# A change to a kernel

A Trainium2 kernel in raw Bass. Each change is traced through the code before it is run; then its result is given, and at the end why.

## The inputs

The reference program's inputs, by name, type and shape:

~~~text
x: float32 [8, 512, 256]
ctx_1024: float32 [8, 512, 256]
L0_attn_w_qkv: float32 [256, 768]
L0_attn_w_proj: float32 [256, 256]
L0_xattn_Wq: float32 [256, 256]
L0_xattn_bq: float32 [256]
L0_xattn_Wk: float32 [256, 256]
L0_xattn_bk: float32 [256]
L0_xattn_Wv: float32 [256, 256]
L0_xattn_bv: float32 [256]
L0_xattn_Wo: float32 [256, 256]
L0_xattn_bo: float32 [256]
L0_ffn_wqkv: float32 [2, 256, 1536]
L0_ffn_q_scale: float32 [2, 64]
L0_ffn_k_scale: float32 [2, 64]
L0_ffn_wo: float32 [2, 512, 256]
L0_ffn_ln_g: float32 [2, 256]
L0_ffn_ln_b: float32 [2, 256]
L0_ffn_w1: float32 [2, 256, 1364]
L0_ffn_b1: float32 [2, 1364]
L0_ffn_w2: float32 [2, 682, 256]
L0_ffn_b2: float32 [2, 256]
~~~

## The kernel

This version passes the check below. Parts that the changes do not touch are left out, as marked.

~~~python
from contextlib import ExitStack
import numpy as np
import concourse.bass as bass
from concourse import mybir
F32 = mybir.dt.float32
F32R = mybir.dt.float32r
BF16 = mybir.dt.bfloat16
ALU = mybir.AluOpType
ACT = mybir.ActivationFunctionType
AX = mybir.AxisListType.X
P = 128
S = 512
D = 256
NB = 8
NV = 2 * NB
# ... lines 16 to 36 left out
CROSS_ORDER = (
    (0, "spread", (), 3), (0, "maxrows", (1,), 1), (0, "ot_out", (2,), 2), (1, "stack", (1,), 0), (1, "stats", (0,), 4), (2, "stats", (1,), 4),
    (2, "val", (0,), 0), (2, "ot", (3,), 2), (2, "ctx_lo", (0,), -1), (2, "val_out", (0,), 0), (2, "val", (1,), 0), (2, "val_out", (1,), 0),
    (2, "tr_hi", (0,), -1), (2, "tr", (0,), -1), (3, "tr", (1,), -1), (3, "heads_lo", (0, 0), -1), (3, "tr_hi", (1,), -1), (3, "ctx_lo", (1,), -1),
    (3, "tr_lo", (0,), -1), (3, "heads_out", (0, 0), -1), (3, "tr_lo", (1,), -1), (5, "out_hi", (0,), 3), (6, "bias1", (0, 0), -1),
    (6, "bias1_out", (0, 0), -1), (6, "heads_hi", (0, 0), -1), (6, "ctx_hi", (0,), -1), (6, "bias1", (0, 1), -1), (7, "bias1_out", (0, 1), -1),
    (8, "maxrows", (0,), 0), (9, "ctx_hi", (1,), -1), (10, "ot", (0,), 1), (10, "maxtr", (1,), 1), (10, "negmax", (1,), 1),
    (11, "heads_lo", (0, 1), -1), (13, "ot_out", (3,), 2), (13, "negmax_out", (1,), 1), (13, "out_hi", (1,), 3), (13, "ot_out", (0,), 1),
    (14, "heads_hi", (0, 1), -1), (14, "bias1_out", (1, 0), -1), (14, "bias1", (1, 0), -1), (14, "heads_lo", (1, 0), -1), (15, "sums", (), 2),
    (15, "heads_out", (0, 1), -1), (15, "heads_hi", (1, 0), -1), (16, "bias1", (1, 1), -1), (16, "bias1_out", (1, 1), -1),
    (16, "heads_out", (1, 0), -1), (17, "ot", (1,), 1), (18, "maxtr", (0,), 0), (18, "negmax", (0,), 0), (18, "inv", (), 2),
    (19, "collect", (0,), 2), (19, "out_lo", (0,), 3), (19, "out_lo", (1,), 3), (20, "add_bo", (), 2), (20, "negmax_out", (0,), 0),
    (21, "heads_lo", (1, 1), -1), (21, "load_ctx", (), -2), (22, "heads_hi", (1, 1), -1), (22, "collect", (1,), 2), (23, "rstd", (0,), 3),
    (23, "norm", (0,), 3), (23, "scale", (0,), 2), (24, "stack", (0,), -1), (25, "rstd", (1,), 3), (25, "norm", (1,), 3),
# ... lines 51 to 67 stand in the diff
                        at[min(slot + 11, 31)] += [("split_w", 1, 0), ("split_w", 1, 1)]
                    if vb == NB - 1 and (kind, part) == ("val", (1,)):
                        at[slot + 3].append(("load_w", 1, 2))
                        at[slot + 11].append(("split_w", 1, 2))
        if step == 2:
            at[10].append(("load_w", 1, 3))
# ... lines 74 to 79 stand in the diff
                both = [("score", b, g, k, half, i), ("amax", a, 4 * g + 2 * i + 1 - half, k)]
                out += [s for s in (both if half == 0 else both[::-1]) if 0 <= s[1] < NV]
            if half:
                n = 16 * b + 4 * g + k - 1
# ... lines 84 to 92 stand in the diff
    ("wrn", 0, -1), ("wqkt", 0, -1), ("wadd", 1, -1), ("wpt", 3, 1), ("wv", None, -1), ("wptc", 2, 1), ("wexp", 1, 0), ("wrecip", 0, 0),
    ("wqn", 0, -1), ("wmax", 2, 0), ("wqkl", 0, -1), ("wscore", 2, 0), ("wscale", 2, 1), ("wqkh", 0, -1), ("wscale", 3, 1), ("wscore", 3, 0),
    ("wrn", 1, -1), ("wmax", 3, 0), ("wqkl", 1, -1), ("wsum", 0, -2), ("wqkt", 1, -1), ("wptc", 3, 1), ("wsq", 0, -2), ("wqn", 1, -1), ("wpv", 0, 1),
    ("wqkh", 1, -1), ("wrot", 0, -2), ("wscale", 0, 0), ("wexp", 2, 0), ("chore_lo", None, 1), ("wrecip", 1, 0), ("wpv", 1, 1), ("wpt", 0, 0),
    ("wexp", 3, 0), ("wptc", 0, 0), ("wpt", 1, 0), ("chore", None, 0), ("woh", None, 1), ("wadd", 0, -2), ("wol", None, 1), ("wscale", 1, 0),
    ("wptc", 1, 0), ("wmax", 0, -1),
)
def window_stages(L, chores):
    out = [("wpad", L)]
    held = []
    first, last = min(k for _, _, k in WINDOW_ORDER), max(k for _, _, k in WINDOW_ORDER)
    for n in range(first, NU + last):
        if n == NU - 1:
# ... lines 106 to 113 stand in the diff
            elif kind == "chore":
                if chores:
                    held.append(chores.pop(0))
                    out += held[-1][0]
            elif kind == "chore_lo":
                if held:
                    out += held.pop(0)[1]
            elif 0 <= u < NU:
                out.append((kind, L, u) if part is None else (kind, L, u, part))
    for c in held:
        out += c[1]
    for c in chores:
        out += c[0] + c[1]
    return out + [("barrier",)]
def mlp_first(L):
    return [("mzero", L), ("mshift", L, 0), ("mshift", L, 1)]
def window_first(L):
    return [("wzero", L)] + [(kind, L, 0, half) for half in range(2) for kind in ("wtr", "wtrh", "wtrl")]
def mlp_stages(L, chores):
    out = [("mtr", L, 0, 0), ("mtr", L, 0, 1)]
    for b in range(NB + 1):
        if b == NB and L == 0:
            out += window_first(1)
        for c in range(6):
            if b < NB:
                out.append(("mup", L, b, c))
                if c == 3:
                    out.append(("mres", L, b))
            if b + 1 < NB and c == 0:
                out.append(("mstat", L, b + 1))
            if b + 1 < NB and c == 1:
                out.append(("mnorm", L, b + 1))
                if b + 2 < NB:
                    out.append(("mshift", L, b + 2))
            if b + 1 < NB and c in (2, 3):
                out.append(("mtr", L, b + 1, c - 2))
            if b >= 1 and c in (1, 2, 3, 4):
                out.append(("mdown", L, b - 1, c - 1))
            if chores and c % 2 and b >= 1:
# ... lines 153 to 162 stand in the diff
    out += mlp_stages(1, [])
    return out
def bank_turns(stages):
    turns, n, fills = {}, [0] * 8, [0] * 8
    ring = [0, 0]
    def use(key, bank, counted=1):
        n[bank] += 1
        fills[bank] += counted
# ... lines 171 to 177 stand in the diff
            use(s, ring[1] % 3)
            ring[1] += 1
        elif kind == "wtr":
            use(s, 2)
        elif kind == "wqk":
            use(s, a[2])
        elif kind == "wqkt":
            use(s, 2 - a[2])
        elif kind == "wval":
            use(s, 0)
        elif kind == "wscore":
            use(s, 4 + a[2] % 2)
        elif kind == "wpt":
# ... lines 191 to 215 left out
TURNS = bank_turns(STAGES)
SEMS = (
    [f"filled{k}" for k in range(8)] + [f"drained{k}" for k in range(8)] +
    ["ident", "minus_half", "ones_v", "ones", "ones_k", "zero3", "tab", "bq", "bvo", "barrier"] +
# ... lines 220 to 229 left out
def build(nc, t):
    with ExitStack() as ctx:
        sem = {n: ctx.enter_context(nc.semaphore("s_" + n)) for n in SEMS}
        PS = ctx.enter_context(nc.psum_tensor("PS", [P, 8, 512], F32))
        X = ctx.enter_context(nc.sbuf_tensor("X", [P, NB, 4, D], F32))
        ident = ctx.enter_context(nc.sbuf_tensor("ident", [P, P], F32))
        mhalf = ctx.enter_context(nc.sbuf_tensor("mhalf", [P, 16], F32))
        def aliases(*tensors):
            with ExitStack() as c:
                return [c.enter_context(nc.sbuf_tensor(*a)) for a in tensors]
        WQ0, WOF0 = aliases(("WQ0", [P, 2, 2, 1536], F32), ("WOF0", [P, 4, 2, D], F32))
# ... lines 241 to 284 stand in the diff
            kT = sb("kT", [P, 4, 2, S], F32R)
            V = sb("V", [P, 4, S], F32)
            SQ = sb("SQ", [P, 2, S], F32)
            RA = sb("RA", [P, 2, S], F32)
            RB = sb("RB", [P, 2, S], F32)
# ... lines 290 to 296 left out
        sb = lambda n, s, d: ctx.enter_context(nc.sbuf_tensor(n, s, d))
# ... lines 298 to 304 left out
        def filled(*stage):
            bank, _, n = TURNS[stage]
            return sem[f"filled{bank}"], n
        def drained(*stage):
            bank, n, _ = TURNS[stage]
            return sem[f"drained{bank}"], n
        def vacant(e, *stage):
            bank, n, _ = TURNS[stage]
# ... lines 313 to 329 left out
        def heads_written(e, vb, qk, tile):
            i = n_split(vb, qk, tile) - 1
            e.wait_ge(sem[f"heads{i % 3}"], 16 * (i // 3 + 1))
        barriers = {}
        def barrier(e):
            k = barriers[e] = barriers.get(e, 0) + 1
            e.drain().then_inc(sem["barrier"], 1)
            e.wait_ge(sem["barrier"], 5 * k)
# ... lines 338 to 345 left out
        def qkv_source(k):
            if k < 6:
                c, kc = divmod(k, 2)
                n = slice(512 * c, 512 * c + 512)
                return WQ[:, kc, 0, n], WQ[:, kc, 1, n], WQ0[:, kc, 1, n], lambda L: t["f_wqkv"][L, kc * P:(kc + 1) * P, n]
            kc = k - 6
            return WOF[:, kc, 0], WOF[:, kc, 1], WOF0[:, kc, 1], lambda L: t["f_wo"][L, kc * P:(kc + 1) * P, :]
# ... lines 353 to 359 left out
        def tensor(pe):
            def tr(vb, half):
# ... lines 362 to 365 left out
                else:
                    pe.wait_ge(sem["normed"], 2 * (vb - NB) + 2)
# ... lines 368 to 370 left out
                m.then_inc(fills("tr", vb, half), 1)
# ... lines 372 to 378 left out
            def rope(vb, qk, tile):
                pe.wait_ge(*drained("tr", vb, 0))
                pe.wait_ge(*drained("tr", vb, 1))
                weights_ready(0, qk)
                bank = vacant(pe, "rope", vb, qk, tile)
                project(vb, qk, tile, qk, bank).then_inc(fills("rope", vb, qk, tile), 1)
            def bias1(vb, qk, tile):
                if qk:
                    pe.wait_ge(sem["ctx_lo"], 2 * (vb - NB) + 2)
                else:
                    pe.wait_ge(*drained("tr", vb, 0))
                    pe.wait_ge(*drained("tr", vb, 1))
                weights_ready(1, qk)
                bank = vacant(pe, "bias1", vb, qk, tile)
                project(vb, qk, tile, qk, bank).then_inc(fills("bias1", vb, qk, tile), 1)
            def val(vb, half):
# ... lines 395 to 401 left out
                m.then_inc(fills("val", vb, half), 1)
            def fold():
# ... lines 404 to 409 left out
                m.then_inc(fills("fold"), 1)
            def amax(vb, h, qt):
# ... lines 412 to 414 left out
                pe.matmul(PS[:, bank, :], QS[rows, s, h // 2, qt * P:(qt + 1) * P], KS[rows, s, h // 2, :],
                          start=True, stop=True).then_inc(fills("amax", vb, h, qt), 1)
            def maxtr(vb, half):
# ... lines 418 to 421 left out
                m.then_inc(fills("maxtr", vb, half), 1)
            def score(vb, g, kt, half, i):
# ... lines 424 to 429 left out
                pe.matmul(PS[:, bank, :], KS[rows, s, pair, kt * P:(kt + 1) * P], QS[rows, s, pair, :],
                          start=True, stop=True).then_inc(fills("score", vb, g, kt, half, i), 1)
            def pv(vb, g, kt):
                if g == 0 and kt == 0:
# ... lines 434 to 436 left out
                    pe.wait_ge(*drained("val", vb, 0))
                    pe.wait_ge(*drained("val", vb, 1))
                for half in range(2):
                    for i in range(2):
                        pe.wait_ge(*drained("score", vb, g, kt, half, i))
                if kt == 0 and (vb or g):
                    pe.wait_ge(sem["ot"], 4 * vb + g)
# ... lines 444 to 446 left out
                m.then_inc(sem["pv"], 1)
            def proj(vb, half):
# ... lines 449 to 451 left out
                bank = vacant(pe, "proj", vb, half)
                for i in range(2):
                    tok = slice((2 * half + i) * P, (2 * half + i + 1) * P)
                    for kc in range(2):
                        m = terms(PS[:, bank, i * D:(i + 1) * D], (OCr[:, kc, 0, tok], OCr[:, kc, 1, tok]),
                                  (WO[:, cross, kc, 0], WO[:, cross, kc, 1]), pe, kc == 0, kc == 1)
                m.then_inc(fills("proj", vb, half), 1)
# ... lines 459 to 464 stand in the diff
                m.then_inc(fills("wtr", L, b, half), 1)
            def window_project(L, u, part, bank):
                b, i = divmod(u, 4)
                if i == 0:
# ... lines 469 to 473 left out
                for kc in range(2):
                    m = terms(PS[:, bank, :], [XT[:, b % 2, kc, k, i * P:(i + 1) * P] for k in range(2)],
                              [WQ[:, kc, k, part * S:(part + 1) * S] for k in range(2)], pe, kc == 0, kc == 1)
# ... lines 477 to 513 left out
                                         PB[:, u % 2, 2 * hp + h, j * P:(j + 1) * P], ident[:])
                m.then_inc(fills("wpt", L, u, hp), 1)
            def wpv(L, u, g):
                i = u % 4
                js = (0, 1) if i else (1,)
                pe.wait_ge(*drained("wval", L, u))
                if g == 0:
                    vacant(pe, "wo", L, u)
                for hp in (2 * g, 2 * g + 1):
                    pe.wait_ge(*drained("wpt", L, u, hp))
                    for j in js:
                        for h in range(2):
                            hh = 2 * hp + h
                            m = pe.matmul(PS[64 * h:64 * h + 64, 3, hp * P:(hp + 1) * P], V[:, i - 1 + j, hh * 64:hh * 64 + 64],
                                          PTB[:, hp, 2 * h + j], start=j == js[0], stop=j == 1)
                m.then_inc(sem["wpv"], 1)
            def wout(L, u):
# ... lines 531 to 534 left out
                for c in range(4):
                    m = terms(PS[:, 2, 0:D], [OTr[:, k, c] for k in range(2)], [WOF[:, c, k] for k in range(2)], pe, c == 0, c == 3)
# ... lines 537 to 567 left out
            does = dict(tr=tr, rope=rope, bias1=bias1, val=val, fold=fold, amax=amax, maxtr=maxtr, score=score, pv=pv, proj=proj, wtr=wtr, wqk=wqk, wval=wval, wqkt=wqkt, wscore=wscore, wpt=wpt, wpv=wpv,
                        wout=wout, mtr=mtr, mup=mup, mdown=mdown, barrier=lambda: barrier(pe))
# ... lines 570 to 572 left out
        def scalar(act):
            def split_w(kind, j):
                for kc in range(2):
                    raw, hi, _ = weight_source(kind, j, kc)
                    act.wait_ge(sem[f"w_in{2 * j + kc}"], 16 * (kind + 1))
                    act.copy(hi, raw).then_inc(sem["w_hi"], 1)
            def tr_hi(vb, half):
                act.wait_ge(*filled("tr", vb, half))
                if vb and half == 0:
                    act.wait_ge(*filled("val", vb - 1, 1))
                act.copy(xT[:, half, 0], PS[:, TURNS["tr", vb, half][0], :]).then_inc(sem["x_hi"], 1)
            def ctx_hi(vb, kc):
                act.wait_ge(sem["ctx_in"], 16 * (vb - NB + 1))
                act.wait_ge(*filled("bias1", vb, 0, 1))
                act.copy(xT[:, kc, 0], tab[:, kc]).then_inc(sem["x_hi"], 1)
            def rope_out(vb, qk, tile):
                act.wait_ge(*filled("rope", vb, qk, tile))
                if vb:
                    act.wait_ge(sem["heads_lo"], n_split(vb - 1, qk, tile))
                act.activation(TM[:, qk, 2 * tile], PS[:, TURNS["rope", vb, qk, tile][0], :], ACT.Copy, scale=1.0 if qk else 0.25).then_inc(
                    drains("rope", vb, qk, tile), 1)
            def bias1_out(vb, qk, tile):
                if vb == NB:
                    act.wait_ge(sem["bq"], 16)
                act.wait_ge(*filled("bias1", vb, qk, tile))
                act.wait_ge(sem["heads_lo"], n_split(vb - 1, qk, tile))
                act.activation(TM[:, qk, tile], PS[:, TURNS["bias1", vb, qk, tile][0], :], ACT.Identity,
                               bias=bq[:, 2 * qk + tile:2 * qk + tile + 1]).then_inc(drains("bias1", vb, qk, tile), 1)
            def heads_hi(vb, qk, tile):
# ... lines 602 to 604 left out
                else:
                    act.wait_ge(*drained("bias1", vb, qk, tile))
                if n > 3:
                    act.wait_ge(sem[f"heads{(n - 1) % 3}"], 16 * ((n - 1) // 3))
                act.copy(HL[:, (n - 1) % 3, 0], TM[:, qk, tile]).then_inc(sem["heads_hi"], 1)
            def val_out(vb, half):
                if vb == 0:
                    act.wait_ge(sem["ones_v"], 1)
                if vb >= 2 and half == 0:
                    act.wait_ge(sem["pv"], 16 * (vb - 1))
                act.wait_ge(*filled("val", vb, half))
# ... lines 616 to 618 left out
                m.then_inc(drains("val", vb, half), 1)
            def negmax(vb, half):
                act.wait_ge(*filled("maxtr", vb, half))
# ... lines 622 to 625 left out
                act.activation(NM[:], PS[0:16, TURNS["maxtr", vb, half][0], :], ACT.Copy, scale=-1.0).then_inc(drains("maxtr", vb, half), 1)
            def score(vb, g, kt, half, i):
                act.wait_ge(*filled("score", vb, g, kt, half, i))
                n = 16 * vb + 4 * g + kt
                if n >= 2 and half == 0 and i == 0:
                    act.wait_ge(sem["pv"], n - 1)
                act.activation(PT[:, kt % 2, 2 * i + half], PS[:, TURNS["score", vb, g, kt, half, i][0], :], ACT.Exp).then_inc(
                    drains("score", vb, g, kt, half, i), 1)
            def ot(vb, g):
                act.wait_ge(sem["pv"], 16 * vb + 4 * g + 4)
                if vb or g >= 2:
                    act.wait_ge(sem[f"ot_out{g % 2}"], 16 * (2 * vb + g // 2))
                act.copy(OT[:, g % 2], PS[:, 3, :]).then_inc(sem["ot"], 1)
            def out_hi(vb, tile):
                act.wait_ge(sem["oc_scaled"], 2 * vb + tile + 1)
                if vb and tile == 0:
# ... lines 642 to 650 stand in the diff
                act.copy(hi, raw).then_inc(sem["mlp_hi"], 1)
            def wtrh(L, b, half):
                act.wait_ge(*filled("wtr", L, b, half))
                if b >= 2:
                    act.wait_ge(*filled("wval", L, 4 * (b - 2) + 3))
                elif L:
                    act.wait_ge(*filled("mtr", 0, NB - 1, 1))
                act.copy(XT[:, b % 2, half, 0, half:half + S], PS[:, 2, :]).then_inc(sem["xt_hi"], 1)
# ... lines 659 to 663 left out
            def wv(L, u):
# ... lines 665 to 667 left out
                act.copy(V[:, u % 4], PS[:, 0, :]).then_inc(drains("wval", L, u), 1)
# ... lines 669 to 696 left out
            def wptc(L, u, hp):
# ... lines 698 to 705 left out
                act.copy(dst, src).then_inc(drains("wpt", L, u, hp), 1)
            def woh(L, u):
# ... lines 708 to 710 left out
                act.copy(OTr[:, 0], PS[:, 3, :].rearrange("p (c t) -> p c t", t=P)).then_inc(sem["o_hi"], 1)
            def mtr(L, b, half):
# ... lines 713 to 715 left out
                act.copy(HT[:, b % 2, half, 0], TT[:]).then_inc(sem["ht_hi"], 1)
            def mup(L, b, c):
                q, n = c % 2, P if c < 5 else 64
                turn = 6 * (NB * L + b) + c
                if c < 5:
                    act.wait_ge(*filled("gate", L, b, c))
                    gate, bias, done = PS[:, 2 * q + 1, :], cols[:, L, 5 + c:6 + c], drains("gate", L, b, c)
                else:
                    act.wait_ge(*filled("mup", L, b, c))
                    gate, bias, done = PS[64:P, 2 * q, :], cols[64:P, L, 10:11], sem["gate5"]
# ... lines 726 to 733 left out
                act.copy(UR[0:n, b % 2, c, 0], U[0:n, q]).then_inc(sem["u_hi"], 1)
            does = dict(split_w=split_w, tr_hi=tr_hi, ctx_hi=ctx_hi, rope_out=rope_out, bias1_out=bias1_out, heads_hi=heads_hi, val_out=val_out,
                        negmax=negmax, score=score, ot=ot, out_hi=out_hi, split_qkv=split_qkv, split_mlp=split_mlp, wtrh=wtrh, wsq=wsq, wv=wv, wqkh=wqkh,
                        wexp=wexp, wptc=wptc, woh=woh, mtr=mtr, mup=mup, barrier=lambda: barrier(act))
# ... lines 738 to 740 left out
        def vector(dve):
            def begin():
                dve.memset(f(NM[:]), 1.0).then_inc(sem["ones"], 1)
                dve.memset(PS[:, 3, :], 0.0).then_inc(sem["zero3"], 1)
            def split_w(kind, j):
                if kind == 0:
                    for kc in range(2):
                        raw, hi, lo = weight_source(kind, j, kc)
                        dve.wait_ge(sem["w_hi"], n_weight(kind, j, kc))
                        dve.tensor_tensor(lo, raw, f(hi), ALU.subtract).then_inc(sem["w_lo"], 1)
            def tr_lo(vb, half):
                bank = TURNS["tr", vb, half][0]
                dve.wait_ge(sem["x_hi"], n_xhi(vb, half))
                dve.tensor_tensor(xT[:, half, 1], PS[:, bank, :], f(xT[:, half, 0]), ALU.subtract).then_inc(drains("tr", vb, half), 1)
            def amax(vb, h, qt):
                dve.wait_ge(*filled("amax", vb, h, qt))
                c = 4 * (h % 2) + h % 8 // 2
                dve.tensor_reduce(MX[:, vb % 2, h // 8, qt, c:c + 1], PS[:, TURNS["amax", vb, h, qt][0], :], AX, ALU.max).then_inc(
                    drains("amax", vb, h, qt), 1)
            def fold():
                dve.wait_ge(*filled("fold"))
                dve.tensor_tensor(bb[:, 1], PS[:, TURNS["fold",][0], 0:D], bb[:, 1], ALU.add).then_inc(drains("fold"), 1)
            def inv(vb):
# ... lines 764 to 767 left out
            def res(vb, half):
                b = vb % NB
                xx = X[:, b, 2 * half:2 * half + 2]
                dve.wait_ge(*filled("proj", vb, half))
                if vb >= NB:
                    dve.wait_ge(sem["x_bo"], vb - NB + 1)
                dve.tensor_tensor(xx, PS[:, TURNS["proj", vb, half][0], :].rearrange("p (t d) -> p t d", t=2), xx, ALU.add).then_inc(
                    drains("proj", vb, half), 1)
            def stats(vb, half):
                n, T = 2 * vb + half, LNT[:, half]
                dve.wait_ge(*drained("proj", vb, half))
                for i in range(2):
                    dve.bn_stats(T[:, 6 * i:6 * i + 6], X[:, vb % NB, 2 * half + i]).then_inc(sem["stats"], 1)
                for i in range(2):
                    dve.wait_ge(sem["stats"], 2 * n + i + 1)
                    m = dve.bn_aggr(T[:, 32 + 2 * i:34 + 2 * i], T[:, 6 * i:6 * i + 6])
                m.then_inc(sem["mean_var"], 1)
            def norm_last(half):
                b, T = NB - 1, LNT[:, half]
                dve.wait_ge(sem["rstd"], 2 * NV - 1 + half)
# ... lines 788 to 790 left out
                m.then_inc(sem["normed_last"], 1)
            def window_consts():
                dve.wait_ge(sem["mask_in"], 16)
                for i in range(2):
                    dve.tensor_copy(mask[:, i], mk[:]).then_inc(sem["mask"], 1)
                dve.tensor_copy(identbf[:], ident[:]).then_inc(sem["mask"], 1)
            def rotations(L):
                dve.wait_ge(sem["rot_in"], 16 * (L + 1))
                if L == 0:
                    dve.wait_ge(sem["qks_in"], 16)
                for j in range(4):
                    dve.tensor_tensor(rot[:, j], rot[:, j], qks[:, L, j:j + 1, :].broadcast_to([P, 4, 64]), ALU.mult).then_inc(sem["rot"], 1)
# ... lines 803 to 813 stand in the diff
                hi, lo = (XT[:, b % 2, half, k, half:half + S] for k in range(2))
                dve.tensor_tensor(lo, PS[:, 2, :], f(hi), ALU.subtract).then_inc(drains("wtr", L, b, half), 1)
            def wrot(L, u, part):
                i = u % 4
                ps = PS[:, part, :].rearrange("p (h d) -> p h d", d=64)
                if u == 0:
                    dve.wait_ge(sem["rot"], 4 * L + 4)
# ... lines 821 to 823 left out
                dve.tensor_tensor(RA[:, part].rearrange("p (h d) -> p h d", d=64), ps,
                                  rot[:, 2 * part, i:i + 1, :].broadcast_to([P, 8, 64]), ALU.mult)
# ... lines 826 to 838 left out
            def wqkl(L, u, part):
# ... lines 840 to 844 left out
                else:
                    hi, lo = (kT[:, :, k, (u % 4) * P:(u % 4 + 1) * P] for k in range(2))
# ... lines 847 to 867 left out
            def wres(L, u):
# ... lines 869 to 872 left out
                dve.tensor_tensor(X[:, b, i], PS[:, 2, 0:D], X[:, b, i], ALU.add).then_inc(drains("wout", L, u), 1)
# ... lines 874 to 901 left out
            def mtr(L, b, half):
                bank, n = TURNS["mtr", L, b, half][0], 2 * (NB * L + b) + half
                if n == 0:
                    dve.wait_ge(sem["cols_in"], 16)
# ... lines 906 to 922 left out
            def mdown(L, b, i):
# ... lines 924 to 927 left out
                dve.tensor_tensor(X[:, b, i], PS[:, bank, 0:D], X[:, b, i], ALU.add).then_inc(drains("mdown", L, b, i), 1)
# ... lines 929 to 943 left out
            does = dict(begin=begin, split_w=split_w, tr_lo=tr_lo, amax=amax, fold=fold, inv=inv, res=res, stats=stats, norm_last=norm_last, window_consts=window_consts, rot=rotations, split_qkv=split_qkv, wzero=wzero,
                        wtrl=wtrl, wrot=wrot, wsum=wsum, wadd=wadd, wqkl=wqkl, wmax=wmax, wrecip=wrecip, wol=wol, wres=wres, mzero=mzero, mstat=mstat,
                        mnorm=mnorm, mtr=mtr, mup=mup, mdown=mdown, barrier=lambda: barrier(dve))
# ... lines 947 to 949 left out
        def gpsimd(pool):
            def begin():
                pool.memset(mhalf[:], -0.5).then_inc(sem["minus_half"], 1)
                pool.memset(VP[:], 1.0).then_inc(sem["ones_v"], 1)
            def split_w(kind, j):
                if kind == 1:
                    for kc in range(2):
                        raw, hi, lo = weight_source(kind, j, kc)
                        pool.wait_ge(sem["w_hi"], n_weight(kind, j, kc))
                        pool.tensor_tensor(lo, raw, f(hi), ALU.subtract).then_inc(sem["w_lo"], 1)
            def mix(vb, qk, tile):
                T = TM[:, qk]
                if vb == 0 and qk == 0 and tile == 0:
                    pool.wait_ge(sem["tab"], 16)
                pool.wait_ge(*drained("rope", vb, qk, tile))
# ... lines 965 to 974 left out
            def heads_lo(vb, qk, tile):
# ... lines 976 to 978 left out
                pool.tensor_tensor(HL[:, hb, 1], TM[:, qk, tile], f(HL[:, hb, 0]), ALU.subtract).then_inc(sem["heads_lo"], 1)
            def ctx_lo(vb, kc):
                pool.wait_ge(sem["x_hi"], n_xhi(vb, 2 + kc))
                pool.tensor_tensor(xT[:, kc, 1], tab[:, kc], f(xT[:, kc, 0]), ALU.subtract).then_inc(sem["ctx_lo"], 1)
            def maxrows(vb, half):
                src = MX[:, vb % 2, half]
                hi, lo = (MB[:, half, :, k] for k in range(2))
                for h, qt in last_maxima(vb, half):
                    pool.wait_ge(*drained("amax", vb, h, qt))
                if vb:
                    pool.wait_ge(*filled("maxtr", vb - 1, half))
                pool.tensor_copy(hi, src).then_inc(sem["max_parts"], 1)
                pool.wait_ge(sem["max_parts"], 2 * (2 * vb + half) + 1)
                pool.tensor_tensor(lo, src, f(hi), ALU.subtract).then_inc(sem["max_parts"], 1)
            def scale(vb, tile):
# ... lines 994 to 997 left out
            def out_lo(vb, tile):
                pool.wait_ge(sem["oc_hi"], 2 * vb + tile + 1)
                pool.tensor_tensor(OCr[:, tile, 1], OC[:, tile], f(OCr[:, tile, 0]), ALU.subtract).then_inc(sem["oc_lo"], 1)
            def rstd(vb, half):
# ... lines 1002 to 1008 left out
                pool.tensor_tensor(T[:, 48:50], T[:, 48:50], mhalf[:, 0:2], ALU.pow).then_inc(sem["rstd"], 1)
            def norm(vb, half):
                b, T = vb % NB, LNT[:, half]
                if vb < NV - 1:
                    pool.wait_ge(sem["rstd"], 2 * vb + half + 1)
# ... lines 1014 to 1016 left out
                    m.then_inc(sem["normed"], 1)
                if vb >= NB:
                    if vb < NV - 1:
                        pool.wait_ge(sem["normed"], 2 * vb + half + 1)
                    else:
                        pool.wait_ge(sem["normed_last"], half + 1)
                    pool.dma_start(t["x2s"][b, :, 2 * half:2 * half + 2, :], X[:, b, 2 * half:2 * half + 2]).then_inc(sem[f"x2_out{b}"], 16)
            def add_bo(vb):
                if vb == NB:
                    pool.wait_ge(*drained("fold"))
                pool.wait_ge(*filled("tr", vb, 1))
# ... lines 1028 to 1030 left out
            def split_qkv(L, k):
                if L:
                    hi, lo, raw, _ = qkv_source(k)
                    pool.wait_ge(sem["qkv_hi"], 10 + k + 1)
                    pool.tensor_tensor(lo, raw, f(hi), ALU.subtract).then_inc(sem["qkv_lo"], 1)
            def split_mlp_lo(L, k):
                hi, lo, raw, _ = mlp_source(k)
                pool.wait_ge(sem["mlp_hi"], 14 * L + k + 1)
                pool.tensor_tensor(lo, raw, f(hi), ALU.subtract).then_inc(sem["mlp_lo"], 1)
# ... lines 1040 to 1044 left out
                pool.tensor_tensor(RI[:, part], RI[:, part], mhalf[:, 0:8], ALU.pow).then_inc(sem["rnorm"], 1)
            def wqn(L, u, part):
                pool.wait_ge(sem["rnorm"], nth("wrn", L, u, part))
                pool.wait_ge(sem["roped"], nth("wadd", L, u, part))
# ... lines 1049 to 1054 stand in the diff
                h = slice(2 * hp, 2 * hp + 2)
                p = PB[:, u % 2, h, k0:]
                pool.wait_ge(sem["recip"], nth("wrecip", L, u, hp // 2))
                pool.tensor_tensor(p, p, RC[:, u % 2, h].unsqueeze(2).broadcast_to([P, 2, 256 - k0]), ALU.mult).then_inc(sem["p_scaled"], 1)
# ... lines 1059 to 1074 left out
            def mres(L, b):
                if L == 0 and b == 0:
                    pool.wait_ge(sem["b2_in"], 16)
# ... lines 1078 to 1100 left out
            does = dict(begin=begin, split_w=split_w, mix=mix, mix_sum=mix_sum, heads_lo=heads_lo, ctx_lo=ctx_lo, maxrows=maxrows, scale=scale,
                        out_lo=out_lo, rstd=rstd, norm=norm, add_bo=add_bo,
                        split_qkv=split_qkv, split_mlp_lo=split_mlp_lo, wpad=wpad, wrn=wrn, wqn=wqn, wscale=wscale, mstat=mstat, mtr=mtr, mup=mup, mres=mres, mdown=mdown,
                        barrier=lambda: barrier(pool))
# ... lines 1105 to 1107 left out
        def sync(sp):
            def load_x(b):
                sp.dma_start(X[:, b], t["x"][b].rearrange("(t p) d -> p t d", p=P)).then_inc(sem[f"x_in{b}"], 16)
            def begin():
                sp.dma_start(ident[:], t["c_ident"]).then_inc(sem["ident"], 16)
                load_x(0)
            def load_w(kind, j):
                if kind == 1 and j == 0:
                    sp.wait_ge(*filled("rope", NB - 1, 1, 1))
                if kind == 1 and j == 2:
                    sp.wait_ge(*filled("val", NB - 1, 1))
                for kc in range(2):
                    raw = weight_source(kind, j, kc)[0]
                    sp.dma_start(raw, t[f"{'sx'[kind]}_{'qkvo'[j]}"][kc * P:(kc + 1) * P, :]).then_inc(sem[f"w_in{2 * j + kc}"], 16)
            def loads():
                sp.dma_start(tab[:], t["c_tab"]).then_inc(sem["tab"], 16)
                sp.wait_ge(sem["ones"], 1)
                for s in range(2):
                    for r in (48, 112):
                        sp.dma_start(f(KS[r:r + 2, s]), f(NM[:])).then_inc(sem["ones_k"], 16)
                for b in range(1, NB):
                    load_x(b)
                sp.dma_start(bq[:], t["xbqk"]).then_inc(sem["bq"], 16)
                sp.dma_start(bb[:], t["xbvo"]).then_inc(sem["bvo"], 16)
            def load_ctx(vb):
# ... lines 1133 to 1137 left out
                sp.dma_start(tab[:], t["ctxT"][:, b * S:(b + 1) * S].rearrange("(k p) s -> p k s", p=P)).then_inc(sem["ctx_in"], 16)
# ... lines 1139 to 1148 left out
            def stack(vb, half):
# ... lines 1150 to 1153 left out
                if vb >= 2:
                    sp.wait_ge(*filled("score", vb - 2, 2 * half + 1, 3, 1, 1))
# ... lines 1156 to 1161 left out
            def negmax_out(vb, half):
                sp.wait_ge(*drained("maxtr", vb, half))
                if vb >= 2:
                    sp.wait_ge(*filled("score", vb - 2, 2 * half + 1, 3, 1, 1))
                for k in range(2):
                    sp.dma_start(f(QS[48 + k:P:64, vb % 2, 4 * half:4 * half + 4]), f(NM[8 * k:8 * k + 8])).then_inc(sem["negmax_in"], 16)
            def ot_out(vb, g):
                sp.wait_ge(sem["ot"], 4 * vb + g + 1)
# ... lines 1170 to 1172 left out
                sp.dma_start(t["od"][vb % 2, g * P:(g + 1) * P], OT[:, g % 2]).then_inc(sem[f"ot_out{g % 2}"], 16)
            def collect(vb, tile):
                for o in range(2):
                    sp.wait_ge(sem[f"ot_out{o}"], 16 * (2 * vb + tile + 1))
# ... lines 1177 to 1180 left out
            def sums(vb):
                for o in range(2):
                    sp.wait_ge(sem[f"ot_out{o}"], 16 * (2 * vb + 2))
# ... lines 1184 to 1187 left out
            def inv_out(vb):
# ... lines 1189 to 1192 left out
            def spread(vb):
                sp.wait_ge(sem["recip_out"], 16 * (vb + 1))
                if vb:
                    sp.wait_ge(sem["oc_scaled"], 2 * vb)
                v = t["rs"].rearrange("(h j) i -> h (j i)", j=8)
                for tile in range(2):
                    rows = v[8 * tile:8 * tile + 8].unsqueeze(1).broadcast_to([8, 16, S])
# ... lines 1200 to 1221 stand in the diff
                if b < 2:
                    sp.wait_ge(*filled("wval", L, NU - 1))
                else:
                    sp.wait_ge(sem["hn"], NB * L + b - 1)
                sp.dma_start(XS[1:P, s], X[0:P - 1, b, :, P:D]).then_inc(sem[f"xs_in{s}"], 16)
                sp.dma_start(XS[0:1, s, 1:4], X[P - 1:P, b, 0:3, P:D]).then_inc(sem[f"xs_in{s}"], 16)
            def mres(L, b):
                if L:
                    if b:
                        sp.wait_ge(sem["x_res"], NB + b)
                    sp.dma_start(Y[:], t["x2s"][b]).then_inc(sem["y_in"], 16)
# ... lines 1233 to 1239 stand in the diff
                    does[s[0]](*s[1:])
            sp.wait_ge(sem["out"], 16 * 2 * NB)
        block = ctx.enter_context(nc.Block())
        block.tensor(tensor)
# ... lines 1244 to 1247 left out
def constants():
    n = np.arange(S, dtype=np.float32)
    inv = (1.0 / np.power(np.float32(10000.0), np.arange(0, 16, 2, dtype=np.float32) / np.float32(16))).astype(np.float32)
    fr = n[:, None] * inv[None, :]
    sin, cos = np.sin(fr), np.cos(fr)
    tab = np.zeros((P, 2, S), np.float32)
    for r in range(P):
        tab[r, 0], tab[r, 1] = cos[:, r % 8], sin[:, r % 8]
    hi = np.arange(0, 64, 2, dtype=np.float32)
    inv = (np.float32(1.0) / np.power(np.float32(10000.0), hi / np.float32(64))).astype(np.float32)
    fr = n[:, None] * inv[None, :]
    base = (hi + np.float32(0.4 * 64)) / np.float32(1.4 * 64)
    scale = np.power(base[None, :], ((n - 256) / np.float32(64))[:, None]).astype(np.float32)
    cos, sin = np.cos(fr), np.sin(fr)
    rot = np.stack([np.concatenate(v, 1) for v in (
        (cos * scale * 8, cos * scale * 8), (-sin * scale * 8, sin * scale * 8),
        (cos / scale, cos / scale), (-sin / scale, sin / scale))]).astype(np.float32)
    rot = np.ascontiguousarray(rot.reshape(4, 4, P, 64).transpose(2, 0, 1, 3))
# ... lines 1266 to 1268 left out
def layout(inputs, NB=8):
# ... lines 1270 to 1299 left out
    cols = np.concatenate([hidden(i["L0_ffn_b1"]).reshape(2, 11, P), np.zeros((2, 1, P), np.float32), i["L0_ffn_ln_g"].reshape(2, 2, P), i["L0_ffn_ln_b"].reshape(2, 2, P)], 1)
# ... lines 1301 to 1318 left out
~~~

## The check

Each version is built for the chip and then run in the instruction-level simulator with its race detector on. The run must end, and the outputs must be finite and agree with the reference within bounds. A version can fail by a data race, a semaphore race, a deadlock, NaN or inf, wrong values, a read of memory that it has not written, or a refusal by the build. The simulator fills memory that was never written with NaN and refuses most reads of bytes that still belong to an earlier tile. The race detector takes semaphore waits and drains, with what follows from them, as order. Queue order serves between TensorE's matmuls and transposes, except in the row-tile case below; on another engine it does not order a compute instruction's write after an earlier compute instruction's read, whatever the distance. It also counts as data races, when nothing orders them, two engines on one PSUM bank and 32-partition quadrant, reads included; two matmuls from different row tiles of one tiling mode into one bank and quadrant; and two Pool instructions in which different Q7 cores both read or both write the same 16 partitions, the cores being counted from each operand's start partition. A wait on an engine's compute instruction covers its earlier compute instructions. Most reads of SBUF or PSUM bytes last written under another tensor's name are refused, padding included.

## Change 1, to the kernel above

~~~diff
--- before.py
+++ after.py
@@ -51,17 +51,40 @@
     (25, "heads_out", (1, 1), -1), (26, "proj", (0,), 3), (26, "res", (0,), 3), (26, "ot", (2,), 1), (27, "inv_out", (), 2), (28, "res", (1,), 3),
     (28, "proj", (1,), 3), (31, "scale", (1,), 2), (31, "ot_out", (1,), 1),
 )
+LAST_STEP = (
+    (0, "spread", (NV - 3,)), (0, "ot_out", (NV - 2, 2)), (0, "load_consts", ()), (0, "load_qkv", (0,)),
+    (2, "ot", (NV - 2, 3)), (3, "ot_out", (NV - 2, 3)), (3, "collect", (NV - 2, 0)), (3, "sums", (NV - 2,)), (3, "collect", (NV - 2, 1)),
+    (4, "out_hi", (NV - 3, 0)), (5, "out_lo", (NV - 3, 0)), (5, "out_hi", (NV - 3, 1)), (6, "out_lo", (NV - 3, 1)),
+    (6, "inv", (NV - 2,)), (7, "inv_out", (NV - 2,)), (8, "spread", (NV - 2,)),
+    (9, "proj", (NV - 3, 0)), (9, "res", (NV - 3, 0)), (9, "stats", (NV - 3, 0)), (9, "rstd", (NV - 3, 0)), (9, "norm", (NV - 3, 0)),
+    (10, "window_consts", ()), (10, "rot", (0,)), (11, "add_bo", (NV - 2,)),
+    (12, "proj", (NV - 3, 1)), (12, "res", (NV - 3, 1)), (12, "stats", (NV - 3, 1)), (12, "rstd", (NV - 3, 1)), (12, "norm", (NV - 3, 1)),
+    (13, "scale", (NV - 2, 0)), (13, "out_hi", (NV - 2, 0)), (13, "scale", (NV - 2, 1)), (14, "out_hi", (NV - 2, 1)),
+    (14, "out_lo", (NV - 2, 0)), (15, "out_lo", (NV - 2, 1)), (16, "add_bo", (NV - 1,)),
+    (18, "proj", (NV - 2, 0)), (18, "res", (NV - 2, 0)), (18, "stats", (NV - 2, 0)), (19, "rstd", (NV - 2, 0)), (20, "norm", (NV - 2, 0)),
+    (21, "proj", (NV - 2, 1)), (21, "res", (NV - 2, 1)), (21, "stats", (NV - 2, 1)), (22, "rstd", (NV - 2, 1)), (22, "norm", (NV - 2, 1)),
+) + tuple((13 + k if k < 4 else 19 + k, "split_qkv", (0, k)) for k in range(10)) + (
+    (31, "ot_out", (NV - 1, 2)), (31, "collect", (NV - 1, 0)),
+)
+LAST_BATCH = {
+    (-3, 0): (("ot", NV - 1, 3), ("ot_out", NV - 1, 3), ("sums", NV - 1), ("collect", NV - 1, 1)),
+    (-1, 0): (("inv", NV - 1), ("inv_out", NV - 1), ("spread", NV - 1)),
+    (0, 0): (("scale", NV - 1, 0), ("out_hi", NV - 1, 0), ("scale", NV - 1, 1), ("out_lo", NV - 1, 0), ("out_hi", NV - 1, 1), ("out_lo", NV - 1, 1)),
+    (0, 58): tuple((kind, NV - 1, half) for half in range(2) for kind in ("res", "stats")),
+    (1, 0): tuple((kind, NV - 1, half) for half in range(2) for kind in ("proj", "rstd")),
+    (1, 58): (("norm_last", 0), ("norm_last", 1), ("norm", NV - 1, 0), ("norm", NV - 1, 1), ("load_mlp", 0)),
+}
 def head_stages():
     out = []
     orders = [(range(0, NB), SELF_ORDER), (range(NB, NV), CROSS_ORDER)]
     lags = [k for _, order in orders for _, _, _, k in order]
-    for step in range(min(lags), NV + max(lags)):
+    for step in range(min(lags), NV + 1):
         a, b = step, step - 1
         at = [[] for _ in range(32)]
         for batches, order in orders:
             for slot, kind, part, k in order:
                 vb = step - k
-                if vb in batches:
+                if vb in batches and (step < NV or k in (0, 1) or vb == NV - 4):
                     at[slot].append((kind, vb) + part)
                     if vb == NB - 1 and (kind, part) == ("rope", (1, 1)):
                         at[min(slot + 3, 31)] += [("load_w", 1, 0), ("load_w", 1, 1)]
@@ -74,6 +97,9 @@
             at[30].append(("split_w", 1, 3))
         if step == 3:
             at[20].append(("fold",))
+        if step == NV:
+            for slot, kind, part in LAST_STEP:
+                at[slot].append((kind,) + part)
         for slot in range(32):
             g, k, half = slot // 8, slot // 2 % 4, slot % 2
             for i in range(2):
@@ -84,9 +110,7 @@
                 if 0 <= n < 16 * NV:
                     out.append(("pv", n // 16, n // 4 % 4, n % 4))
             out += at[slot]
-        if step == NV:
-            out.append(("load_qkv", 0))
-    return out + [("norm_last", 0), ("norm_last", 1)]
+    return out + [("pv", NV - 1, 3, 3)]
 WINDOW_ORDER = (
     ("wscore", 0, 0), ("wqk", 1, -1), ("wscore", 1, 0), ("wtr", None, -2), ("wtrl", None, -2), ("wsum", 1, -1), ("wrot", 1, -1), ("wres", None, 2),
     ("wmax", 1, 0), ("wval", None, -1), ("wout", None, 2), ("wtrh", None, -2), ("wpt", 2, 1), ("wqk", 0, -2), ("wsq", 1, -1), ("wexp", 0, 0),
@@ -106,8 +130,10 @@
             out += mlp_first(L)
         if n == NU + last - 1:
             out += [("mstat", L, 0), ("mnorm", L, 0)]
-        for kind, part, k in WINDOW_ORDER:
+        for place, (kind, part, k) in enumerate(WINDOW_ORDER):
             u = n - k
+            if L == 0:
+                out += LAST_BATCH.get((n, place), ())
             if kind in ("wtr", "wtrh", "wtrl"):
                 if n >= 0 and n % 4 < 2 and n // 4 + 1 < NB:
                     out.append((kind, L, n // 4 + 1, n % 4))
@@ -153,10 +179,9 @@
                 out += chores.pop(0)
     return out + [("barrier",)]
 def all_stages():
-    qkv = [("split_qkv", 0, k) for k in range(10)]
-    out = [("begin",)] + [("load_w", 0, j) for j in range(4)] + [("loads",)] + [("split_w", 0, j) for j in range(4)] + head_stages() + [("barrier",), ("window_consts",), ("rot", 0)] + window_first(0) + qkv[:6] + [("load_mlp", 0)]
-    out += window_stages(0, [(qkv[6:8], []), (qkv[8:10], [])] + [([("split_mlp", 0, k)], [("split_mlp_lo", 0, k)]) for k in range(14)])
-    out += [("rot", 1), ("load_qkv", 1)]
+    out = [("begin",)] + [("load_w", 0, j) for j in range(4)] + [("loads",)] + [("split_w", 0, j) for j in range(4)] + head_stages() + list(LAST_BATCH[-3, 0]) + window_first(0)
+    out += window_stages(0, 6 * [([], [])] + [([("split_mlp", 0, k)], [("split_mlp_lo", 0, k)]) for k in range(14)])
+    out += [("load_rot",), ("rot", 1), ("load_qkv", 1)]
     out += mlp_stages(0, [[("split_qkv", 1, k)] for k in range(10)])
     out += [("load_mlp", 1)]
     out += window_stages(1, [([("split_mlp", 1, k)], [("split_mlp_lo", 1, k)]) for k in range(14)])
@@ -171,7 +196,9 @@
         turns[key] = (bank, n[bank], fills[bank])
     for s in stages:
         kind, a = s[0], s[1:]
-        if kind in ("tr", "rope", "bias1", "val", "maxtr", "proj", "amax", "fold"):
+        if s in (("proj", NV - 1, 0), ("proj", NV - 1, 1)):
+            use(s, 3)
+        elif kind in ("tr", "rope", "bias1", "val", "maxtr", "proj", "amax", "fold"):
             use(s, 4 + ring[0] % 4)
             ring[0] += 1
         elif kind == "score":
@@ -241,44 +268,46 @@
         WQ, WOF = aliases(("WQ", [P, 2, 2, 1536], F32R), ("WOF", [P, 4, 2, D], F32R))
         with ExitStack() as c1:
             sb = lambda n, s, d: c1.enter_context(nc.sbuf_tensor(n, s, d))
-            QS = sb("QS", [P, 2, 8, S], F32R)
-            KS = sb("KS", [P, 2, 8, S], F32R)
+            TM = sb("TM", [P, 2, 4, S], F32)
             HL = sb("HL", [P, 3, 2, S], F32R)
             xT = sb("xT", [P, 2, 2, S], F32R)
+            WO0, = aliases(("WO0", [P, 2, 2, 2, D], F32))
+            WO = sb("WO", [P, 2, 2, 2, D], F32R)
             cst = sb("cst", [P, 2, S], F32)
-            VP = sb("VP", [P, 2, 4, 16, 17], F32)
-            PT = sb("PT", [P, 2, 4, S], F32)
             OT = sb("OT", [P, 2, S], F32)
             OC = sb("OC", [P, 2, S], F32)
+            OCr = sb("OCr", [P, 2, 2, S], F32R)
             RT = sb("RT", [P, 64], F32)
             RR = sb("RR", [P, 64], F32)
-            OCr = sb("OCr", [P, 2, 2, S], F32R)
-            TM = sb("TM", [P, 2, 4, S], F32)
+            LNT = sb("LNT", [P, 2, 64], F32)
+            bb = sb("bb", [P, 2, D], F32)
+            tab = sb("tab", [P, 2, S], F32)
+            W0, = aliases(("W0", [P, 2, 2, 3, D], F32))
+            W = sb("W", [P, 2, 2, 3, D], F32R)
+            bq = sb("bq", [P, 4], F32)
             MX = sb("MX", [P, 2, 2, 4, 8], F32)
             MB = sb("MB", [P, 2, 4, 2, 8], F32R)
             NM = sb("NM", [16, S], F32R)
-            W0, WO0 = aliases(("W0", [P, 2, 2, 3, D], F32), ("WO0", [P, 2, 2, 2, D], F32))
-            W = sb("W", [P, 2, 2, 3, D], F32R)
-            WO = sb("WO", [P, 2, 2, 2, D], F32R)
-            bb = sb("bb", [P, 2, D], F32)
-            LNT = sb("LNT", [P, 2, 64], F32)
-            tab = sb("tab", [P, 2, S], F32)
-            bq = sb("bq", [P, 4], F32)
+            VP = sb("VP", [P, 2, 4, 16, 17], F32)
+            PT = sb("PT", [P, 2, 4, S], F32)
+            QS = sb("QS", [P, 2, 8, S], F32R)
+            KS = sb("KS", [P, 2, 8, S], F32R)
         c2 = ctx
         sb = lambda n, s, d: c2.enter_context(nc.sbuf_tensor(n, s, d))
         sb("room", [P, 8192], F32)
         W10, W20 = aliases(("W10", [P, 2, 2, 1408], F32), ("W20", [P, 6, 2, D], F32))
         W1 = sb("W1", [P, 2, 2, 1408], F32R)
         W2 = sb("W2", [P, 6, 2, D], F32R)
+        sb("room2", [P, 256], F32)
         rot = sb("rot", [P, 4, 4, 64], F32)
         mask = sb("mask", [P, 2, 256], BF16)
         identbf = sb("identbf", [P, P], BF16)
         cols = sb("cols", [P, 2, 16], F32)
         b2 = sb("b2", [P, 2, D], F32)
+        qks = sb("qks", [P, 2, 4, 64], F32)
+        mk = sb("mk", [P, 256], F32)
         XS, HN, ST = aliases(("XS", [P, 2, 4, P], F32), ("HN", [P, 2, 4, D], F32), ("ST", [P, 2, 128], F32))
         XT = sb("XT", [P, 2, 2, 2, S + 2], F32R)
-        qks = sb("qks", [P, 2, 4, 64], F32)
-        mk = sb("mk", [P, 256], F32)
         with ExitStack() as c3:
             sb = lambda n, s, d: c3.enter_context(nc.sbuf_tensor(n, s, d))
             qT = sb("qT", [P, 2, 8, 2, P], F32R)
@@ -459,6 +488,10 @@
             def wtr(L, b, half):
                 if L:
                     pe.wait_ge(*drained("mdown", 0, b, 3))
+                elif b < NB - 1:
+                    pe.wait_ge(sem["normed"], 2 * (NB + b) + 2)
+                else:
+                    pe.wait_ge(sem["normed_last"], 2)
                 vacant(pe, "wtr", L, b, half)
                 for i in range(4):
                     m = pe.transpose(PS[:, 2, i * P:(i + 1) * P], X[:, b, i, half * P:(half + 1) * P], ident[:])
@@ -642,9 +675,10 @@
                     act.wait_ge(*filled("proj", vb - 1, 1))
                 act.copy(OCr[:, tile, 0], OC[:, tile]).then_inc(sem["oc_hi"], 1)
             def split_qkv(L, k):
-                hi, _, raw, _ = qkv_source(k)
-                act.wait_ge(sem[f"qkv_in{k // 2}"], 32 * (L + 1))
-                act.copy(hi, raw).then_inc(sem["qkv_hi"], 1)
+                if L:
+                    hi, _, raw, _ = qkv_source(k)
+                    act.wait_ge(sem[f"qkv_in{k // 2}"], 32 * (L + 1))
+                    act.copy(hi, raw).then_inc(sem["qkv_hi"], 1)
             def split_mlp(L, k):
                 hi, _, raw, _ = mlp_source(k)
                 act.wait_ge(sem[f"mlp_in{k}"], 16 * (L + 1))
@@ -803,11 +837,15 @@
             def split_qkv(L, k):
                 if L == 0:
                     hi, lo, raw, _ = qkv_source(k)
+                    dve.wait_ge(sem[f"qkv_in{k // 2}"], 32)
+                    dve.tensor_copy(hi, raw).then_inc(sem["qkv_hi"], 1)
                     dve.wait_ge(sem["qkv_hi"], k + 1)
                     dve.tensor_tensor(lo, raw, f(hi), ALU.subtract).then_inc(sem["qkv_lo"], 1)
             def wzero(L):
                 if L:
                     dve.wait_ge(*filled("mtr", 0, NB - 1, 1))
+                else:
+                    dve.wait_ge(sem["pv"], 16 * NV)
                 dve.memset(f(XT[:, :, 1, :, 0:1]), 0.0).then_inc(sem["xt_zero"], 1)
             def wtrl(L, b, half):
                 dve.wait_ge(sem["xt_hi"], nth("wtrh", L, b, half))
@@ -1049,6 +1087,8 @@
                 ra = RA[:, part].rearrange("p (h d) -> p h d", d=64)
                 pool.tensor_tensor(ra, ra, RI[:, part].unsqueeze(2).broadcast_to([P, 8, 64]), ALU.mult).then_inc(sem["qk_normed"], 1)
             def wpad(L):
+                if L == 0:
+                    pool.wait_ge(sem["pv"], 16 * NV)
                 pool.memset(f(qT[:]), 0.0).then_inc(sem["q_pad"], 1)
             def wscale(L, u, hp):
                 k0 = 0 if u % 4 else P
@@ -1200,22 +1240,27 @@
                     sp.dma_start(cst[:, tile], rows).then_inc(sem["recip_in"], 16)
             def load_qkv(L):
                 if L == 0:
-                    sp.wait_ge(*filled("score", NV - 1, 3, 3, 1, 1))
+                    for tile in range(2):
+                        heads_written(sp, NV - 1, 1, tile)
+                        heads_written(sp, NV - 1, 0, tile)
                 for k in range(10):
                     _, _, raw, src = qkv_source(k)
                     sp.dma_start(raw, src(L)).then_inc(sem[f"qkv_in{k // 2}"], 16)
             def load_mlp(L):
+                if L == 0:
+                    sp.wait_ge(sem["normed_last"], 2)
                 for k in range(14):
                     _, _, raw, src = mlp_source(k)
                     sp.dma_start(raw, src(L)).then_inc(sem[f"mlp_in{k}"], 16)
-            def window_consts():
+            def load_consts():
+                sp.wait_ge(*filled("val", NV - 1, 1))
                 sp.dma_start(mk[:], t["c_mask"]).then_inc(sem["mask_in"], 16)
                 sp.dma_start(qks[:], t["f_qks"]).then_inc(sem["qks_in"], 16)
-            def rotations(L):
+                sp.dma_start(cols[:], t["f_cols"]).then_inc(sem["cols_in"], 16)
+                sp.dma_start(b2[:], t["f_b2"]).then_inc(sem["b2_in"], 16)
+                load_rot()
+            def load_rot():
                 sp.dma_start(rot[:], t["c_rot"]).then_inc(sem["rot_in"], 16)
-                if L == 0:
-                    sp.dma_start(cols[:], t["f_cols"]).then_inc(sem["cols_in"], 16)
-                    sp.dma_start(b2[:], t["f_b2"]).then_inc(sem["b2_in"], 16)
             def mshift(L, b):
                 s = b % 2
                 sp.wait_ge(*drained("wout", L, 4 * b + 3))
@@ -1233,7 +1278,7 @@
             does = dict(begin=begin, load_w=load_w, loads=loads, load_ctx=load_ctx, heads_out=heads_out, stack=stack, negmax_out=negmax_out, ot_out=ot_out, collect=collect,
                         sums=sums, inv_out=inv_out, spread=spread,
                         load_qkv=load_qkv,
-                        load_mlp=load_mlp, window_consts=window_consts, rot=rotations, mshift=mshift, mres=mres,
+                        load_mlp=load_mlp, load_consts=load_consts, load_rot=load_rot, mshift=mshift, mres=mres,
                         barrier=lambda: barrier(sp))
             for s in STAGES:
                 if s[0] in does:
~~~

### Trace

1. The hunks in order.
 - `LAST_STEP`, `LAST_BATCH`: the tail of cross attention (batches 13 to 15) is merged into step 16 and the first window trips.
 - `head_stages`: stops at `NV + 1`, filters lags at step 16, and appends `("pv", 15, 3, 3)`.
 - `window_stages`: inserts `LAST_BATCH` by `(n, place)`.
 - `all_stages`: the barrier between head and window goes; `load_rot` is new.
 - `bank_turns`: `proj` of batch 15 uses bank 3.
 - Allocation: the c1 tensors are reordered; `room2` is added; `qks` and `mk` move.
 - PE `wtr`: waits `normed` or `normed_last`.
 - `split_qkv(0, k)`: both halves on DVE, with `qkv_in`, `qkv_hi`, `qkv_lo`.
 - `wzero` and `wpad`: wait `pv` 16*NV.
 - SP: `load_qkv`, `load_mlp`, `load_consts` and `load_rot` get new waits and places.

2. Is every stage still emitted once? At step 16 the loop keeps lag 1 (batch 15) and `vb == NV - 4`, which is `stats(12, ·)`. Lag 2 (batch 14) and lag 3 (batch 13) come from `LAST_STEP`. Batch 14 has `ot_out 2`, `ot 3`, `ot_out 3`, both collects, `sums`, `inv`, `inv_out`, `spread`, `add_bo`, both `scale`, `out_hi`, `out_lo`, `proj`, `res`, `stats`, `rstd`, `norm`. Batch 15's remainder is in slot 31 and `LAST_BATCH`. The pv loop at step 16 ends at 16*15+12+3-1 = 254, so the appended pv is number 255, once. `WINDOW_ORDER` has 59 entries, so place 58 exists, and trips start at -2. Complete.

3. The layout, in bytes from the c1 base. `aliases` frees at return, so WQ is 0 to 24576 and WOF 24576 to 32768. New c1: TM to 16384, HL to 28672, xT to 36864, WO to 45056, cst 49152, OT 53248, OC 57344, OCr 65536, RT and RR 66048, LNT 66560, bb 68608, tab 72704, W 84992, bq, MX, MB, NM near 88096, VP 96800, PT 113184, QS 145952, KS 178720. Window side: room to 32768, W1 55296, W2 67584, room2 68608, rot 72704, mask, identbf, cols, b2, qks, mk to 79232, XT 95680, qT 112064, kT 128448, V, SQ, RA, RB to 148928. rot falls on tab, the constants on W, W1/W2 on WO through bb. The c1 sizes are unchanged; c2 grows by 1024, and the c3 total cannot be formed because lines 290 to 304 are left out.

4. Can `load_consts` overwrite live tab or W? It waits `filled("val", 15, 1)`. PE's `bias1(15, 1, ·)`, a step earlier, waited `ctx_lo` 16, and Pool's `ctx_lo` waited `x_hi`, so both tab readers are finished. W's last reader is that val or an earlier matmul. DVE writes mask only after `mask_in`, and identbf follows on the same queue. `rotations` waits `rot_in` 16*(L+1); `load_rot` supplies the second increment after the window's barrier. Ordered.

5. Can `load_qkv(0)` overwrite TM, HL or xT? `heads_written` for the four splits of batch 15 spans all three `heads{i % 3}` semaphores at their last counts. Those DMAs followed `heads_lo`, which read TM. xT is closed by `load_consts` standing just before on SP. On DVE the hi copy waits `qkv_in` 32, which both DMAs of the pair must complete; then `dve.wait_ge(sem["qkv_hi"], k + 1)` separates the hi copy from lo overwriting raw. ACT increments `qkv_hi` only in layer 1, past a barrier, so no foreign increment meets these waits.

6. Do XT, qT and kT race the end of attention? `wzero` and `wpad` wait `pv` 256, so VP and PT have no reader left. `wtrh` on ACT waits only `filled("wtr", …)`, but PE issues wtr after the last pv, and a wait covers PE's earlier work. MX, MB, NM and bq reached that pv through maxtr, negmax, bias and score. QS and KS were read by scores, whose drains pv waits for. Nothing live remains.

7. X without the barrier: `normed` rises once per half for batches 0 to 14, reaching 30. Block 0 asks for 2*8+2 = 18, block 6 for 30, block 7 uses `normed_last` 2. For the DMA that reads X into `x2s`, the wait before `wres` writes is in lines left out.

8. Bank 3. proj(15, 0) is turn 1, with `vacant` asking nothing. Does the ot(15, 3) read collide? proj needs OCr for batch 15, which comes through collect and `ot_out`, hence after that ACT copy; proj's own wait lines 449 to 451 are left out, though the same wait serves every batch. proj(15, 1) asks `drained3` 1, given by `res(15, 0)`. The first `wo` turn asks 2, and `wpv` for u = 0 comes at n = 1, place 40, after proj. The groups of proj(15) and of `wpv` for u = 0 are sequential, so `first_mm` clearing `has_written` bits in the bank, which the Trainium skill's PSUM page describes, harms no open sum.

9. Deadlock: DVE reaches `res(15, 0)` at (0, 58) and blocks on proj at (1, 0). PE's trips up to 0 need only DVE work placed earlier. proj needs Pool `out_lo` at (0, 0), which needs SP `spread` at (-1, 0), which needs DVE `inv` at (-1, 0). DVE order is res0, stats0, res1, stats1, and PE's proj1 needs only res0. `rstd` at (1, 0) follows stats, and `norm_last` at (1, 58) follows rstd. In step 16, SP's `collect(14, 0)` at slot 3 may wait for slot 5 out_lo, which needs only SP's slot 0 spread. No cycle.

10. LNT: `stats` waits only `drained("proj", …)`. Does it overwrite T while Pool `norm(13, ·)` reads? norm(13, 1) is at slot 12, out_lo(14, 1) at slot 15 on the same Pool queue, and proj(14) consumes that out_lo. The same holds for 15 with out_lo at (0, 0) after norm(14). This closes provided proj's unseen wait is on `oc_lo`.

11. `load_mlp(0)` waits `normed_last` 2. That follows proj(15) (WO, OCr), scale (cst), the reciprocal DMAs (RT, RR), add_bo (bb, through `x_bo`) and LNT's last read. Six empty chores put split_mlp at n = 4, after the load.

12. No fault is found. The riskiest new access is the DMA of W1/W2 over cst, OCr, WO and LNT, closed by `sp.wait_ge(sem["normed_last"], 2)`; next is XT over VP, closed by `pv` 16*NV and PE order. The remaining doubt is in unseen waits and the c3 space total. The forecast is a pass.

Verdict before the run: it passes the check (chance of passing: 77 in 100).

### Result

The version passed the check.

## Why change 1 passed

A near version deadlocked:

~~~text
DeadlockException: Deadlock detected!
simulate(): machine quiescent with 20 timeline(s) still parked — deadlock:
  core 0 I-10250: parked on SemWait { wait: SyncWait { sync_type: semaphore, id: 110, ant_name: Some("s_drained2"), wait_mode: sem_ge_imm, wait_value: Some(342), wait_reg: None }, receive_overhead_ns: 29 }
  core 0 I-24507: parked on SemWait { wait: SyncWait { sync_type: semaphore, id: 161, ant_name: Some("s_pv"), wait_mode: sem_ge_imm, wait_value: Some(256), wait_reg: None }, receive_overhead_ns: 4 }
[cut]
~~~

From that version to this one (the hunks that bear on the fault; 5 others are left out):

~~~diff
--- before.py
+++ after.py
@@ -110,5 +111,5 @@
                     out.append(("pv", n // 16, n // 4 % 4, n % 4))
             out += at[slot]
-    return out
+    return out + [("pv", NV - 1, 3, 3)]
 WINDOW_ORDER = (
     ("wscore", 0, 0), ("wqk", 1, -1), ("wscore", 1, 0), ("wtr", None, -2), ("wtrl", None, -2), ("wsum", 1, -1), ("wrot", 1, -1), ("wres", None, 2),
~~~

The change moves the tail of attention into the window trips, so its new waits must be reachable. The easiest place to break was the last `pv`. In `head_stages` the loop over slots emits number 16*b + 4*g + k - 1. With `range(min(lags), NV + 1)` the last step has b = 15, so the loop ends at 254. Only `return out + [("pv", NV - 1, 3, 3)]` issues number 255, which brings `pv` to 256. Three waits need 256: `ot(15, 3)` on ACT, and `wzero` and `wpad` in layer 0.

The near version had `return out`, so `pv` stopped at 255. Its message shows `s_pv` waiting for 256. The wait on `s_drained2` for 342 fits the same stall: 1024 scores over three banks give bank 2 341 turns, the first `wtr` is turn 342, and its drain by `wtrl` stands behind `wzero` on DVE. PE is then likely parked at the second `wtr`; the message does not name the instructions.

The deciding rule comes from the code: a wait is met only if its increments are emitted. The other near-version differences are not separated by any run.

On a chip. No chip run of this version is shown, and a pass in the simulator leaves that open.

The trace in hindsight. The forecast was right. Step 2 decided it: the loop ends at 254 and the appended `pv` is number 255, issued once. Step 6 relied on that 256, and step 9 rightly found no cycle.

Step 3 is false in "W1/W2 on WO through bb": W1 starts at 32768, inside xT, which ends at 36864, so it covers xT's tail too. The order still holds, since `load_mlp` comes after the last `val`. Step 2 is also inexact in "Batch 15's remainder is in slot 31 and `LAST_BATCH`": `add_bo` of batch 15 stands at slot 16 of `LAST_STEP`. It is still emitted once, so the step's conclusion stands.

Steps 7, 8 and 10 rested on left-out lines: the wait before `wres`, and the waits of `proj`. Step 3's space total also could not be formed. The pass settles all of these for the build and the checker.

To carry over. When a software-pipelined loop is cut short and its tail moved elsewhere, count the last index that each lagged emission reaches, and compare the total of increments with every wait that asks for the full count.
